# A change to a kernel

A Trainium2 kernel in raw Bass. Each change is traced through the code before it is run; then its result is given, and at the end why.

## The inputs

From the reference program:

~~~python
kernel_name = 'mk_decoder_postln_d1_seqx_r8_2929b8'
~~~

The reference program's inputs, by name, type and shape:

~~~text
x: float32 [2, 256, 128]
ctx_512: float32 [2, 512, 64]
L0_attn_Wq: float32 [128, 128]
L0_attn_bq: float32 [128]
L0_attn_Wk: float32 [8, 128]
L0_attn_Wv: float32 [8, 128]
L0_attn_bv: float32 [8]
L0_attn_Wo: float32 [128, 128]
L0_attn_bo: float32 [128]
L0_xattn_Wk: float32 [128, 128]
L0_xattn_bk: float32 [128]
L0_xattn_Wq: float32 [128, 128]
L0_xattn_bq: float32 [128]
L0_xattn_Wv: float32 [128, 128]
L0_xattn_bv: float32 [128]
L0_xattn_Wck: float32 [64, 128]
L0_xattn_bck: float32 [128]
L0_xattn_Wcq: float32 [128, 128]
L0_xattn_bcq: float32 [128]
L0_xattn_Wcv: float32 [64, 128]
L0_xattn_bcv: float32 [128]
L0_xattn_Wp: float32 [128, 128]
L0_xattn_bp: float32 [128]
L0_ffn_Wg: float32 [8, 128]
L0_ffn_W1: float32 [8, 512, 128]
L0_ffn_b1: float32 [8, 512]
L0_ffn_Wo: float32 [128, 256]
L0_ffn_bo: float32 [128]
~~~

## The kernel

This version passes the check below. Parts that the changes do not touch are left out, as marked.

~~~python
from contextlib import ExitStack
import numpy as np
import concourse.bass as bass
from concourse import mybir
F32 = mybir.dt.float32
BF16 = mybir.dt.bfloat16
U32 = mybir.dt.uint32
ALU = mybir.AluOpType
ACT = mybir.ActivationFunctionType
AX = mybir.AxisListType
P = 128
B, T, C, H, D = 2, 256, 128, 16, 8
TC, CC = 512, 64
E, HF = 8, 256
N = B * T
QT = T // P
SCALE = float(D) ** -0.5
EPS_LN = 1e-5
EPS_TOP = 1e-9
NEG = -1.0e30
HALF = 64
MROW = 48
VD = D + 1
VW = 32
TERMS = ((0, 0), (0, 1), (1, 0), (1, 1), (2, 0), (0, 2))
TERM_RUNS = (((0, 0, 2, 1), (0, 5, 1, 1), (1, 2, 2, 1), (2, 4, 1, 1)),
             ((0, 0, 3, 2), (1, 1, 2, 2), (2, 5, 1, 1)))
PAIRS = H // 2
EVICT = {"kA": "act", "qA": "act", "qB": "act", "kB": "act", "qC": "act", "kC": "act"}
NPT = 8
CROSS_ORDER = ("BC", "CB")
PROJ_BIAS = {"qB": 1, "qC": 2, "kB": 3}
NROW = 4
N_FILL, FILL_FIRST = 8, 5
ORDER = """
K SPLIT.0 SPLIT.1 RS.qA00 RS.qA01 RS.kA0 S.A00 KC S.A00*2 RS.qA11 S.A00 S.A01 K MASK S.A00 S.A01 S.A00 S.A01
S.A00 BSEL S.A00 RS.kA1 S.A01*3 MT.A00 S.A01*2 RS.qA10 MT.A01 S.A11 S.A10 MS.A00 U.A00 S.A10 U.A00 S.A11 S.A10
CLEAR U.A01*2 S.A11 VA U.A01 S.A10 U.A01 S.A10 U.A00 S.A11 U.A00 PV.A01*2 S.A11 S.A10 PV.A00 MS.A01 PV.A00 TY.A0
S.A10 S.A11 KSPLIT YT.00 BIAS WO.00 RS.kC010 RS.kC001 LN.00 S.A10 S.A11 RS.kC111 XT.00 RS.kC000 PROJ.kB0
PROJ.qC0 MT.A10 K RS.kC011 RS.kB00 S.A11 PROJ.qB0 RS.qC01 RS.qC00 MT.A11 S.C01*2 RS.qB00 RS.qB01 S.C01 S.C00
RS.kB01 S.B00 U.A10 S.B00*2 U.A11 S.C00 MS.A10 S.C00 S.B00 U.A10 S.B00 U.A11 S.B01 S.B00 U.A11 S.B00 S.C00
MS.A11 U.A11 S.C00 U.A10 S.B00 S.B01 U.A10 S.C00 MS.B00 PV.A11 S.C00*2 PV.A11 MT.B00 S.C00*2 PV.A10 S.C01 B1
S.B01 PV.A10 S.C00 S.C01 TY.A1 U.B00 S.B01 S.C01 YT.10 U.B00 S.C00 U.B00 S.B01 WO.10 S.B01 S.C01 RS.kC110
RS.kC100 S.B01 S.C00 PV.B00 LN.10 S.B01 S.C00 VC.0 MS.B01 XT.10 S.C01 VC.1 PROJ.qC1 K RS.kC101 MT.B01 S.C00 K
PROJ.qB1 RS.qC10 RS.qC11 S.C00 S.C01 PV.B00 RS.qB11 W1.3 S.C10 U.B01 S.C11 MT.C00 S.C01 U.B00 S.C01 U.B01
S.C10*2 U.B01 S.C01 U.B01 S.C01 PV.B00 S.C01 U.C00 S.C01 PV.B00 S.C11 U.C00 W1.2 S.C10 RS.qB10 S.C10 S.C01
MS.C00 U.C00 PV.B01*2 S.C10 U.C00 S.C10 PV.B01 S.C10 PV.B01 W1.1 MT.C01 U.C00 S.C11*2 W1.0 TY.B0 PROJ.kB1 U.C00
PV.C00*2 U.C00 S.C10*2 PV.C00 RS.kB11 U.C00 S.C10*2 PV.C00*2 S.C10 MS.C01 U.C01 S.C10 PV.C00 U.C01 S.C10 RS.kB10
S.C10 S.C11 U.C01 PV.C00*2 S.C11 U.C01 S.B11 MT.C10 U.C01 S.C11 PV.C01 S.C11 PV.C01 S.C11 U.C01 S.B10 PV.C01
U.C01 S.C11*2 U.C01 PV.C01*2 S.C11 U.C10 S.B10 U.C10 PV.C01 S.C11*2 U.C10 PV.C01*2 S.C11 U.C10 S.C11 U.C10
PV.C10 MS.C10 S.B10*2 U.C10 PV.C10 MS.C11 MT.C11 U.C10 S.B10*2 TY.C0 S.B10*2 U.C10 PV.C10*2 YT.01 U.C11 MS.B10
U.C11 S.B11*2 PV.C10*2 S.B11 U.C11*2 WO.01 PV.C10*2 MT.B10 S.B11*2 U.C11*2 PV.C11*3 S.B11*2 U.C11 MS.B11 U.C11
PV.C11*2 LN.01 PV.C11 XT.01 U.B10 PV.C11 MT.B11 PV.C11 U.B10*2 GATE.0 F.00 F.01 U.B10 U.B11 PV.B10*2 U.B11
PV.B10 U.B11 PV.B10 TY.C1 F.00*2 U.B11 F.01 PV.B11*4 F.00 TY.B1 F.01*2 YT.11 F.01 WO.11 F.00*3 LN.11 F.01*2 F.00
XT.11 GATE.1 F.10 F.01 F.11 GT.00 F.11 OUT.00 F.11*3 GT.01 F.10*2 F.11 F.10*3 OUT.01 F.10*2 F.11*2 GT.10 OUT.10
GT.11 LF.00 LF.01 OUT.11 LF.10 K*2 LF.11 K
"""
def plan():
    runs = {"K": [("K", n) for n in range(N_FILL)]}
    single = [("VA",), ("KC",), ("VC", 0), ("VC", 1), ("B1",)] + [("W1", n) for n in range(E // 2)]
    single += [("CLEAR",), ("MASK",), ("KSPLIT",), ("BIAS",), ("BSEL",)]
    single += [("SPLIT", b) for b in range(B)] + [("PROJ", n, b) for n in ("qB", "kB", "qC") for b in range(B)]
    single += [("RS", n, b, g) for n in ("qA", "qB", "kB", "qC") for b in range(B) for g in range(2)]
    single += [("RS", "kA", b) for b in range(B)] + [("RS", "kC", b, g, j) for b in range(B) for g in range(2) for j in range(2)]
    single += [(k, p, b, g) for k in ("MS", "MT") for p in "ABC" for b in range(B) for g in range(2)]
    single += [("TY", p, b) for p in "ABC" for b in range(B)]
    single += [(k, b, cross) for k in ("YT", "WO", "LN", "XT") for b in range(B) for cross in range(2)]
    single += [("GATE", b) for b in range(B)] + [(k, b, t) for k in ("GT", "OUT", "LF") for b in range(B) for t in range(QT)]
    for s in single:
        runs[s[0] + ("." if s[1:] else "") + "".join(str(x) for x in s[1:])] = [s]
    for b in range(B):
        for p in "ABC":
            for g in range(2):
                name = f"{p}{b}{g}"
                if p == "C":
                    runs["S." + name] = [("S", p, b, g, 2 * n + i, qt) for n in range(4) for qt in range(QT) for i in range(2)]
                else:
                    runs["S." + name] = [("S", p, b, g, h, qt) for h in range(4 if p == "A" else 8) for qt in ((None,) if p == "B" else range(QT))]
                runs["U." + name] = [("U", p, b, g, hh, j) for hh in range(1 if p == "A" else 2) for j in range(0, 4, 2 if p == "B" else 1)]
                runs["PV." + name] = [("PV", p, b, g, hh, kt) for hh in range(1 if p == "A" else 2) for kt in range(4 if p == "C" else 2)]
        for t in range(QT):
            runs[f"F.{b}{t}"] = [("F", b, e, t) for e in range(E)]
    out = []
    for token in ORDER.split():
        name, _, count = token.partition("*")
        for _ in range(int(count or 1)):
            out.append(runs[name].pop(0))
    assert not any(runs.values())
    return out
def build(nc, packs, out):
    steps = plan()
    mb_of = {s[1:4]: n for n, s in enumerate(s for s in steps if s[0] == "MS")}
    unit_of = {s[1:]: n for n, s in enumerate(s for s in steps if s[0] == "U")}
    unit_name = {n: u for u, n in unit_of.items()}
    last_kt = {"A": 1, "B": 1, "C": 3}
    pv_of = {s[1:5]: n for n, s in enumerate(s for s in steps if s[0] == "PV" and s[5] == last_kt[s[1]])}
    unit_pv = {n: pv_of[u[:4]] for u, n in unit_of.items()}
    f_of = {s[1:]: n for n, s in enumerate(s for s in steps if s[0] == "F")}
# ... lines 99 to 102 left out
    with ExitStack() as stack:
        def sb(name, shape, dt=F32):
            return stack.enter_context(nc.sbuf_tensor(name, shape, dt))
        def ps(name, shape):
            return stack.enter_context(nc.psum_tensor(name, shape, F32))
        def sem(name):
            return stack.enter_context(nc.semaphore(name))
# ... lines 110 to 123 left out
        bias_row = sb("bias_row", [P, 6, C])
# ... lines 125 to 127 left out
        bias_col = first[0][:, T + 2 * C + D:]
# ... lines 129 to 142 left out
        v_b = sb("v_b", [P, N // P, H * VD + VW - VD])
        v_c = sb("v_c", [P, B * TC // P, H * VD + VW - VD])
        part = {k: sb(f"part_{k}", [P, 3, N], BF16) for k in ("q", "k", "qC")}
        parts_of = {"qA": part["q"], "kA": part["k"], "qB": part["q"], "kB": part["k"], "qC": part["qC"]}
# ... lines 147 to 149 left out
        left_of = {"qA": left["q"], "qB": left["q"], "kA": left["k"], "kB": left["k"], "qC": val_c}
        b1_stack = sb("b1_stack", [P, 2 * HF], BF16)
        NMB = len(mb_of)
# ... lines 153 to 188 left out
        cleared = {k: sem(f"cleared_{k}") for k in ("kA", "vA", "vB", "vC", "b1")}
        chain_pool, chain_dve = sem("chain_pool"), sem("chain_dve")
        s_bias, s_warm, s_blank = sem("bias_scaled"), sem("warm_made"), sem("blank_made")
        s_parts = {k: sem(f"parts_{k}") for k in (
            "qA0", "kA0", "qA1", "kA1", "qB0", "kB0", "qC0", "qB1", "kB1", "qC1", "kC", "b1")}
# ... lines 194 to 204 left out
        def wait_full(eng, name):
            r, k = filled[name]
            eng.wait_ge(full[r], k + 1)
            return region[r]
        def emptied(ins, name):
            ins.then_inc(free[filled[name][0]], 1)
        def wait_emptied(eng, name):
            r, k = filled[name]
            eng.wait_ge(free[r], k + 1)
        def y_slot(part, b, g):
            return y_sb[:, {"A": 2 * b, "B": 4 - 4 * b, "C": 6 - 4 * b}[part] + g, :]
        def words(t):
            return t.bitcast(F32)
        def rows_of(head):
            return slice(HALF * (head % 2), HALF * (head % 2) + HALF)
        def stacked(s):
            _, name, b = s[:3]
            if name == "kA":
                return [(rows_of(i), k_stack_a[rows_of(i), b, i, :]) for i in range(2)]
            if name == "kC":
                g, j = s[3:]
                return [(slice(0, P), k_stack_c[:, 4 * g + j:4 * g + j + 3:2, b * TC:(b + 1) * TC])]
            pairs = slice(4 * s[3], 4 * s[3] + 4)
            dst = {"kB": k_stack_b, "qA": q_pairs_a, "qB": q_stack["B"], "qC": q_stack["C"]}[name]
            return [(slice(0, P), dst[:, pairs, b * T:(b + 1) * T])]
        def restacked(s, o):
            if s[1] == "kA":
                return o[:, 0:T]
            return o[:].rearrange("p (n q) -> p n q", n=2 if s[1] == "kC" else 4)
        def head_values(v):
            return v[:, 0:H * VD].rearrange("p (h w) -> p h w", w=VD)[:, :, 0:D]
        @block.tensor
        def _(pe):
            def take(r, name):
                if fills[r]:
                    pe.wait_ge(free[r], fills[r])
                filled[name] = (r, fills[r])
                fills[r] += 1
                return region[r]
            def give(ins, name):
                ins.then_inc(full[filled[name][0]], 1)
            turn = {"w": 0, "t": 0}
            def ring(kind, name):
                r = f"{kind}{turn[kind] % 2}"
                turn[kind] += 1
                return take(r, name)
            def select(o, cols, side, j, r, group, values):
                rows = slice(32 * group, 32 * group + 32)
                return nc.tensor.matmul(o[:, cols], sel[rows, side, j, r, :], values[rows, :], start=(r == 0), stop=(r == 2))
            def fill():
                r = f"t{turn['t'] % 2}"
                if fills[r]:
                    pe.wait_ge(free[r], fills[r])
                nc.tensor.matmul(region[r][:, 0:512], blank[:, 0:P], blank[:], start=True, stop=True)
# ... lines 259 to 270 left out
            for s in steps:
                kind = s[0]
                if kind == "S":
                    _, part, b, g, h, qt = s
                    head = 8 * g + h
                    if h == 0 and not qt:
                        wait_emptied(pe, ("RS", "q" + part, b, g))
                        if part == "A":
                            pe.wait_ge(cleared["kA"], 1)
                            wait_emptied(pe, ("RS", "kA", b))
                        elif part == "B":
                            wait_emptied(pe, ("RS", "kB", b, g))
                            pe.wait_ge(s_mask, 1)
                        else:
                            for j in range(2):
                                wait_emptied(pe, ("RS", "kC", b, g, j))
                    o = ring("w", s)
                    q0 = b * T
# ... lines 289 to 292 left out
                    if part == "B":
# ... lines 294 to 297 left out
                        for i in range(2):
                            cols = slice(i * HALF, (i + 1) * HALF)
                            last = nc.tensor.matmul(own[:, :, cols], at_q[half, i, :],
                                                    tri_q[half, None, cols].to_broadcast([HALF, 2, HALF]),
                                                    start=False, stop=(i == 1))
                    elif part == "C":
                        last = nc.tensor.matmul(o[:], q_stack[part][half, pair, q0 + qt * P:q0 + (qt + 1) * P],
                                                k_stack_c[half, pair, b * TC:(b + 1) * TC], start=True, stop=True)
                    give(last, s)
                elif kind == "K":
                    fill()
                elif kind == "VA":
                    o = ring("w", "vA")
                    for i in range(N // P):
                        last = nc.tensor.matmul(o[:, i * D:(i + 1) * D], x0T[i // QT][:, i % QT * P:(i % QT + 1) * P],
                                                w_a[:, 2 * C:2 * C + D], start=True, stop=True)
                    give(last, "vA")
                elif kind == "KC":
                    pe.wait_ge(ld_ctx, 16)
                    o = ring("t", s)
                    for i in range(2):
                        last = nc.tensor.matmul(o[:, i * 512:(i + 1) * 512], wc[:, 0, :],
                                                ctxT[:, i * 512:(i + 1) * 512], start=True, stop=True)
                    give(last, s)
                elif kind == "RS":
                    _, name, b = s[:3]
                    side = 0 if name[0] == "q" else 1
                    pe.wait_ge(s_parts["kC" if name == "kC" else f"{name}{b}"], 3)
                    if name == "kA":
                        o = ring("w", s)
                        for r in range(3):
                            last = select(o, slice(0, T), side, 0, r, 0, parts_of["kA"][:, r, b * T:(b + 1) * T])
                    elif name == "kC":
                        _, _, _, g, j = s
                        o = ring("t", s)
                        for r in range(3):
                            for i in range(2):
                                last = select(o, slice(i * TC, (i + 1) * TC), side, j, r, 2 * g + i,
                                              part_c[:, r, b * TC:(b + 1) * TC])
                    else:
                        g = s[3]
                        o = ring("t", s)
                        for j in range(2):
                            for r in range(3):
                                for i in range(2):
                                    c0 = i * 512 + j * T
                                    last = select(o, slice(c0, c0 + T), side, j, r, 2 * g + i,
                                                  parts_of[name][:, r, b * T:(b + 1) * T])
                    give(last, s)
                elif kind == "VC":
                    pe.wait_ge(ld_ctx, 16)
                    o = ring("t", s)
# ... lines 350 to 353 left out
                    give(last, s)
                elif kind == "MT":
                    mb = mb_of[s[1:4]]
                    pe.wait_ge(s_mpart, mb + 1)
# ... lines 358 to 448 left out
                elif kind == "YT":
                    if s[2]:
                        pe.wait_ge(s_ytok, s[1] + 1)
                    else:
                        wait_emptied(pe, ("TY", "A", s[1]))
                    o = take("m", s)
                    for i in range(QT):
# ... lines 456 to 474 left out
                elif kind == "PROJ":
                    _, name, b = s
                    wait_emptied(pe, ("XT", b, 0))
                    o = ring("w", s)
                    last = nc.tensor.matmul(o[:, 0:T], wx[:, ("qB", "kB", "qC").index(name), :], x1T[:, b * T:(b + 1) * T],
# ... lines 480 to 518 left out
        def _(dve):
            V = nc.vector
            linked = [0]
            def link(ins):
                linked[0] += 1
                ins.then_inc(chain_dve, 1)
                dve.wait_ge(chain_dve, linked[0])
            def split(name, b, o, scale):
                cols = slice(b * T, (b + 1) * T)
                dve.wait_ge(s_parts[f"{name}{b}"], 1)
                return V.scalar_tensor_tensor(out=left_of[name][:, cols], in0=o, scalar=scale, in1=parts_of[name][:, 0, cols],
                                              op0=ALU.mult, op1=ALU.subtract)
            def split_low(name, b, bias):
                cols = slice(b * T, (b + 1) * T)
                done, rest_of = s_parts[f"{name}{b}"], left_of[name][:, cols]
                V.tensor_scalar(parts_of[name][:, 1, cols], rest_of, bias, None, ALU.add).then_inc(done, 1)
                dve.wait_ge(done, 2)
                V.scalar_tensor_tensor(out=parts_of[name][:, 2, cols], in0=rest_of, scalar=bias, in1=parts_of[name][:, 1, cols],
                                       op0=ALU.add, op1=ALU.subtract).then_inc(done, 1)
            def variance(b, tiles):
                for i in tiles:
                    ins = V.bn_stats(stats[:, b, i, :], z[:, b, i, :])
                link(ins)
                for i in tiles:
                    ins = V.bn_aggr(mv[:, b, i, :], stats[:, b, i, :])
                ins.then_inc(s_var, 1)
# ... lines 545 to 550 left out
            for side in range(2):
                for j in range(2):
# ... lines 553 to 558 left out
                    if (side, j) == (1, 0):
                        dve.wait_ge(ld_first, 16)
                        V.tensor_scalar(bias_col[:, 0:3], bias_col[:, 0:3], SCALE, None, ALU.mult).then_inc(s_bias, 1)
            ins.then_inc(s_sel, 1)
            for i in range(2):
                ins = V.tensor_reduce(out=row_ones[:, i:i + 1], in_=ident[:, HALF * i + MROW:HALF * i + MROW + 3],
                                      axis=AX.X, op=ALU.max)
            link(ins)
            V.tensor_tensor(row_ones[:, 2:3], row_ones[:, 0:1], row_ones[:, 1:2], ALU.add).then_inc(s_rows, 1)
            dve.wait_ge(s_bias, 1)
            for s in steps:
# ... lines 570 to 586 left out
                elif kind == "SPLIT":
                    b = s[1]
                    emptied(split("qA", b, wait_full(dve, ("qA", b))[:, 0:T], SCALE), ("qA", b))
                    wait_emptied(dve, ("qA", b))
                    split_low("qA", b, bias_col[:, 0:1])
                    emptied(split("kA", b, wait_full(dve, ("kA", b))[:, 0:T], 1.0), ("kA", b))
                    wait_emptied(dve, ("kA", b))
                    split_low("kA", b, zero[:])
                elif kind == "VA":
                    o = wait_full(dve, "vA")
                    dve.wait_ge(ld_row, 16)
                    dve.wait_ge(cleared["vA"], 1)
                    ins = V.tensor_tensor(v_a[:, :, 0:D], o[:, 0:4 * D].rearrange("p (i d) -> p i d", d=D),
                                          bias_row[:, 0:1, 0:D].to_broadcast([P, 4, D]), ALU.add)
                    emptied(ins, "vA")
                elif kind == "RS" and EVICT[s[1]] == "dve":
                    o = restacked(s, wait_full(dve, s))
                    dve.wait_ge(s_rows, 1)
                    if s[1] == "kA":
                        dve.wait_ge(cleared["kA"], 1)
                    for rows, dst in stacked(s):
                        ins = V.tensor_scalar(dst, o[rows], row_ones[rows, 2:3] if s[1][0] == "k" else zero[rows], None, ALU.add)
                    emptied(ins, s)
                elif kind == "VC":
                    dve.wait_ge(cleared["vC"], 1)
                    dve.wait_ge(ld_row, 16)
                    o = wait_full(dve, s)
                    for i in range(4):
                        ins = V.tensor_tensor(head_values(v_c[:, 4 * s[1] + i, :]),
                                              o[:, i * P:(i + 1) * P].rearrange("p (h d) -> p h d", d=D),
                                              bias_row[:, 2, :].rearrange("p (h d) -> p h d", d=D), ALU.add)
                    emptied(ins, s)
                elif kind == "TY":
                    _, part, b = s
                    o = wait_full(dve, s).rearrange("p (n w) -> p n w", w=VW)
                    link(V.reciprocal(ysum[:], o[:, :, D:D + 1]))
                    dst = ytok[:, b if part == CROSS_ORDER[b][0] or part == "A" else B, :].rearrange("p (n d) -> p n d", d=D)
                    emptied(V.tensor_tensor(dst, o[:, :, 0:D], ysum[:].to_broadcast([P, 32, D]), ALU.mult), s)
                    wait_emptied(dve, s)
                    if part == CROSS_ORDER[b][1]:
                        V.tensor_tensor(ytok[:, b, :], ytok[:, b, :], ytok[:, B, :], ALU.add).then_inc(s_ytok, 1)
                elif kind == "WO":
                    _, b, cross = s
                    o = wait_full(dve, s)
                    dve.wait_ge(s_xres, 1 if not cross else 2 + b)
                    if (b, cross) == (0, 0):
                        dve.wait_ge(s_parts["b1"], 3)
                    ins = V.tensor_tensor(z[:, b, :, :], o[:, 0:T].rearrange("p (i c) -> p i c", c=C),
                                          xpb[:, 2 * b:2 * b + 2, :], ALU.add)
                    emptied(ins, s)
                    wait_emptied(dve, s)
                    variance(b, range(QT))
                elif kind == "PROJ":
                    _, name, b = s
                    o = wait_full(dve, s)
                    if name == "qC":
                        dve.wait_ge(s_parts["kC"], 3)
                    first_op = split(name, b, o[:, 0:T], 1.0 if name == "kB" else SCALE)
                    if name == "qC":
                        link(first_op)
                        dve.wait_ge(cleared["vB"], 1)
                        for i in range(QT):
                            ins = V.tensor_tensor(head_values(v_b[:, 2 * b + i, :]),
                                                  o[:, T + i * C:T + (i + 1) * C].rearrange("p (h d) -> p h d", d=D),
                                                  bias_row[:, 1, :].rearrange("p (h d) -> p h d", d=D), ALU.add)
                        emptied(ins, s)
                    else:
                        emptied(first_op, s)
                        wait_emptied(dve, s)
                    split_low(name, b, bias_col[:, PROJ_BIAS[name]:PROJ_BIAS[name] + 1])
                elif kind == "GATE":
                    b = s[1]
                    t = {k: gate[:, b, n, :, :] for n, k in enumerate(
                        ("logit", "stat", "small", "exp", "score", "top", "index", "weight", "one0", "one1", "comb"))}
                    small = lambda n: t["small"][:, :, n:n + 1]
                    o = wait_full(dve, s)
                    V.tensor_reduce(out=t["stat"][:, :, 0], in_=o[:, 0:QT * E].rearrange("p (i e) -> p i e", e=E),
                                    axis=AX.X, op=ALU.max, negate=True).then_inc(s_lmax, 1)
                    wait_emptied(dve, s)
                    link(V.reciprocal(small(0), t["stat"][:, :, 1:2]))
                    link(V.tensor_tensor(t["score"], t["exp"], small(0).to_broadcast([P, QT, E]), ALU.mult))
                    for i in range(QT):
                        ins = V.max(out=t["top"][:, i, :], in_=t["score"][:, i, :])
                    link(ins)
                    for i in range(QT):
                        ins = V.max_index(gate_i[:, b, i, :], t["top"][:, i, :], t["score"][:, i, :])
                    link(ins)
                    link(V.tensor_copy(t["index"], gate_i[:, b]))
                    link(V.tensor_tensor(small(1), t["top"][:, :, 0:1], t["top"][:, :, 1:2], ALU.add))
                    link(V.tensor_scalar(small(2), small(1), EPS_TOP, None, ALU.add))
                    link(V.reciprocal(small(3), small(2)))
                    link(V.tensor_tensor(t["weight"][:, :, 0:2], t["top"][:, :, 0:2],
                                         small(3).to_broadcast([P, QT, 2]), ALU.mult))
                    link(V.tensor_tensor(small(4), t["weight"][:, :, 0:1], t["weight"][:, :, 1:2], ALU.add))
                    link(V.tensor_scalar(t["weight"][:, :, 2:4], t["weight"][:, :, 0:2], 0.5, None, ALU.mult))
                    for i in range(QT):
# ... lines 683 to 685 left out
                    link(ins)
                    link(V.tensor_tensor(t["comb"], t["one0"], t["one1"], ALU.add))
                elif kind == "F":
                    _, b, e, t = s
# ... lines 690 to 692 left out
                    product = gated[:, n % 2, :]
                    emptied(V.scalar_tensor_tensor(out=product, in0=tanh_b[:, n % 4, :], scalar=1.0, in1=o[:, 0:HF],
                                                   op0=ALU.add, op1=ALU.mult), s)
                    if (e, t) == (1, 0):
                        for i in range(QT):
                            ins = V.scalar_tensor_tensor(out=xpb[:, 2 * b + i, :], in0=bias_row[:, 5, :],
                                                         scalar=gate[:, b, 2, i, 4:5], in1=x2[:, 2 * b + i, :],
                                                         op0=ALU.mult, op1=ALU.add)
# ... lines 701 to 718 left out
        def _(act):
            A = nc.scalar
            act.wait_ge(s_warm, 1)
            A.activation(warm[:], warm[:], ACT.Exp)
            act.wait_ge(s_bias, 1)
            def high(name, full_name, b, scale, bias):
                o = wait_full(act, full_name)
                A.activation(parts_of[name][:, 0, b * T:(b + 1) * T], o[:, 0:T], ACT.Identity, bias=bias,
                             scale=scale).then_inc(s_parts[f"{name}{b}"], 1)
            def high_self(b):
                high("qA", ("qA", b), b, SCALE, bias_col[:, 0:1])
                o = wait_full(act, ("kA", b))
                A.activation(parts_of["kA"][:, 0, b * T:(b + 1) * T], o[:, 0:T], ACT.Copy).then_inc(s_parts[f"kA{b}"], 1)
            for s in steps:
                kind = s[0]
                if kind == "SPLIT":
                    high_self(s[1])
                elif kind == "U":
                    n = unit_of[s[1:]]
                    o = wait_full(act, s)
                    if n >= NPT:
                        act.wait_ge(s_pv, unit_pv[n - NPT] + 1)
                    dst = probs[:, n % NPT, :]
                    if s[1] == "B":
                        ins = A.activation(dst.rearrange("p (i q) -> p i q", i=2)[:, :, 0:T + P],
                                           o.rearrange("p (i q) -> p i q", i=2)[:, :, 0:T + P], ACT.Exp)
                    else:
                        ins = A.activation(dst, o[:], ACT.Exp)
                    emptied(ins, s)
                elif kind == "PV" and s[4:] == (0 if s[1] == "A" else 1, last_kt[s[1]]):
                    part, b, g, hh = s[1:5]
                    act.wait_ge(s_pv, pv_of[s[1:5]] + 1)
                    if (part, b, g) == ("C", 0, 1):
                        act.wait_ge(s_b1, 48)
                    emptied(A.activation(y_slot(part, b, g), region["y"][:], ACT.Copy), ("Y", part, b, g))
                elif kind == "MT":
                    mb = mb_of[s[1:4]]
                    o = wait_full(act, s).bitcast(BF16)
                    if mb >= NROW:
                        act.wait_ge(s_shift[mb - NROW], 32)
                    emptied(A.activation(mrow[:, mb % NROW, :], o[0:24, 0:T], ACT.Copy), s)
                elif kind == "XT":
                    _, b, cross = s
                    o = wait_full(act, s)
                    emptied(A.activation((x2T if cross else x1T)[:, b * T:(b + 1) * T], o[:, 0:T], ACT.Copy), s)
                elif kind == "YT":
                    o = wait_full(act, s)
                    emptied(A.activation(yT[:, s[1], :], o[:, 0:T], ACT.Copy), s)
                elif kind == "GT":
                    o = wait_full(act, s)
                    emptied(A.activation(gT[s[1]][:, s[2], :], o[:, 0:HF], ACT.Copy), s)
                elif kind == "KC":
                    o = wait_full(act, s)
                    A.activation(part_c[:, 0, :], o[:], ACT.Identity, bias=bias_col[:, 4:5]).then_inc(s_parts["kC"], 1)
                    emptied(A.activation(val_c[:], o[:], ACT.Identity, bias=bias_col[:, 4:5]), s)
                elif kind == "RS" and EVICT[s[1]] == "act":
                    o = restacked(s, wait_full(act, s))
                    if s[1][0] == "k":
                        act.wait_ge(s_rows, 1)
                    if s[1] == "kA":
                        act.wait_ge(cleared["kA"], 1)
                    for rows, dst in stacked(s):
                        if s[1][0] == "k":
                            ins = A.activation(dst, o[rows], ACT.Identity, bias=row_ones[rows, 2:3])
                        else:
                            ins = A.activation(dst, o[rows], ACT.Copy)
                    emptied(ins, s)
                elif kind == "PROJ":
                    _, name, b = s
                    high(name, s, b, 1.0 if name == "kB" else SCALE, bias_col[:, PROJ_BIAS[name]:PROJ_BIAS[name] + 1])
                elif kind == "GATE":
                    b = s[1]
                    act.wait_ge(s_lmax, b + 1)
                    o = wait_full(act, s)
                    for i in range(QT):
                        ins = A.activation(gate[:, b, 3, i, :], o[:, i * E:(i + 1) * E], ACT.Exp,
                                           bias=gate[:, b, 1, i, 0:1], accum_out=gate[:, b, 1, i, 1:2])
                    emptied(ins, s)
                elif kind == "F":
                    n = f_of[s[1:]]
                    o = wait_full(act, s)
                    if n >= 4:
                        wait_emptied(act, f_steps[n - 4])
                    A.activation(tanh_b[:, n % 4, :], o[:, HF:2 * HF], ACT.Tanh, scale=0.5).then_inc(s_tanh, 1)
        @block.gpsimd
        def _(pool):
            G = nc.gpsimd
            linked = [0]
            def link(ins):
                linked[0] += 1
                ins.then_inc(chain_pool, 1)
                pool.wait_ge(chain_pool, linked[0])
            def split(val, parts, done):
                link(G.tensor_tensor(val, val, parts[0], ALU.subtract))
                G.tensor_copy(parts[1], val).then_inc(done, 1)
                pool.wait_ge(done, 2)
                G.tensor_tensor(parts[2], val, parts[1], ALU.subtract).then_inc(done, 1)
            def norm(b, tiles, n, dst):
                for i in tiles:
                    ins = G.tensor_scalar(dst[:, i, :], z[:, b, i, :], mv[:, b, i, 0:1], rstd[:, n, i:i + 1],
                                          ALU.subtract, ALU.mult)
                return ins
            link(G.memset(ident[:], 0.0))
# ... lines 822 to 824 left out
            G.affine_select(out=ident_bf[:], in_=ident_bf[:], compare_op=ALU.not_equal, fill=1.0, base=0,
                            pattern=[[-1, P]], channel_multiplier=1).then_inc(s_ident_bf, 1)
            G.memset(v_a[:], 1.0).then_inc(cleared["vA"], 1)
            G.memset(words(k_stack_a[:].rearrange("p b i k -> p (b i k)")), 0.0).then_inc(cleared["kA"], 1)
            G.memset(half_neg[:], -0.5)
            for s in steps:
                kind = s[0]
                if kind == "CLEAR":
                    pool.wait_ge(s_parts["kA0"], 3)
                    for n in range(B * TC // P):
                        ins = G.memset(v_c[:, n, :], 1.0)
                    ins.then_inc(cleared["vC"], 1)
                    G.memset(v_b[:], 1.0).then_inc(cleared["vB"], 1)
                    G.memset(words(b1_stack[:]), 0.0).then_inc(cleared["b1"], 1)
                    for e in range(1, E):
                        ins = G.memset(expert_no[:, e:e + 1], float(e))
                    ins.then_inc(s_small, 1)
                elif kind == "MASK":
# ... lines 843 to 873 left out
                    G.memset(expert_no[:, 0:1], 0.0).then_inc(s_mask, 1)
                elif kind == "KSPLIT":
                    wait_emptied(pool, ("KC",))
                    quarters = [slice(n * T, (n + 1) * T) for n in range(4)]
                    for cols in quarters:
                        ins = G.tensor_tensor(val_c[:, cols], val_c[:, cols], part_c[:, 0, cols], ALU.subtract)
                    link(ins)
                    for cols in quarters:
                        ins = G.tensor_copy(part_c[:, 1, cols], val_c[:, cols])
                    ins.then_inc(s_parts["kC"], 1)
                    pool.wait_ge(s_parts["kC"], 2)
                    for cols in quarters:
                        ins = G.tensor_tensor(part_c[:, 2, cols], val_c[:, cols], part_c[:, 1, cols], ALU.subtract)
                    ins.then_inc(s_parts["kC"], 1)
                elif kind == "BIAS":
                    pool.wait_ge(ld_row, 16)
                    pool.wait_ge(ld_rest, 16)
                    for i in range(N // P):
                        ins = G.tensor_tensor(xpb[:, i, :], x_sb[:, i, :], bias_row[:, 3, :], ALU.add)
                    ins.then_inc(s_xres, 1)
                    pool.wait_ge(ld_b1, 16)
                    G.tensor_copy(b1_part[0], b1_sb).then_inc(s_parts["b1"], 1)
                    pool.wait_ge(s_parts["b1"], 1)
                    split(b1_sb, b1_part, s_parts["b1"])
                elif kind == "BSEL":
                    link(G.memset(words(bias_sel[:].rearrange("p e n -> p (e n)")), 0.0))
                    for r in range(3):
                        ins = G.affine_select(out=bias_sel[0:3 * E], in_=bias_sel[0:3 * E], compare_op=ALU.not_equal, fill=1.0,
                                              base=-8 * r, pattern=[[-1, E], [0, P]], channel_multiplier=1)
                        if r < 2:
                            link(ins)
                    ins.then_inc(s_bsel, 1)
                elif kind in ("WO", "OUT"):
                    n, b = var_of[s], s[1]
                    pool.wait_ge(s_var, n + 1)
                    i = slice(s[2], s[2] + 1) if kind == "OUT" else slice(0, QT)
                    link(G.tensor_scalar(rstd[:, n, i], mv[:, b, i, 1], EPS_LN, None, ALU.add))
                    link(G.tensor_tensor(rstd[:, n, i], rstd[:, n, i], half_neg[:, i], ALU.pow))
                elif kind == "LN":
                    _, b, cross = s
                    norm(b, range(QT), var_of[("WO", b, cross)], (x2 if cross else x1)[:, 2 * b:2 * b + 2, :]).then_inc(s_xn, 1)
                elif kind == "LF":
                    _, b, t = s
                    norm(b, range(t, t + 1), var_of[("OUT", b, t)], fin[:, 2 * b:2 * b + 2, :]).then_inc(s_fin, 1)
                elif kind == "MS":
                    _, part, b, g = s
                    mb = mb_of[s[1:4]]
                    if part == "B":
                        pool.wait_ge(s_joined, joined_of[(part, b, g)] + 1)
                    else:
                        wait_emptied(pool, ("S", part, b, g, 3 if part == "A" else 7, QT - 1))
                    rest_of = (mneg[:, mb, 2:0:-1, :] if part == "B" else mneg[:, mb, 0:2, :]).rearrange("p a (i n) -> p a i n", i=2)
                    link(G.tensor_copy(mpart[:, mb, :, :, 0, :], rest_of))
                    link(G.tensor_tensor(rest_of, rest_of, mpart[:, mb, :, :, 0, :], ALU.subtract))
                    link(G.tensor_copy(mpart[:, mb, :, :, 1, :], rest_of))
                    G.tensor_tensor(mpart[:, mb, :, :, 2, :], rest_of, mpart[:, mb, :, :, 1, :],
                                    ALU.subtract).then_inc(s_mpart, 1)
                elif kind == "XT" and not s[2]:
                    b = s[1]
                    pool.wait_ge(s_xn, xt_of[(b, 0)] + 1)
                    for i in range(QT):
                        ins = G.tensor_tensor(xpb[:, 2 * b + i, :], x1[:, 2 * b + i, :], bias_row[:, 4, :], ALU.add)
                    ins.then_inc(s_xres, 1)
        @block.sync
        def _(sp):
            sp.dma_start(first[0][:], packs["first_0"]).then_inc(ld_first, 16)
            sp.dma_start(first[1][:], packs["first_1"]).then_inc(ld_second, 16)
            sp.dma_start(ctx_pack, packs["ctx"]).then_inc(ld_ctx, 16)
            sp.dma_start(bias_row[:].rearrange("p n c -> p (n c)"), packs["rows"].partition_broadcast(P)).then_inc(ld_row, 16)
            sp.dma_start(rest[:], packs["rest"]).then_inc(ld_rest, 16)
            sp.dma_start(b1_sb, packs["b1"]).then_inc(ld_b1, 16)
            stored = 0
            for s in steps:
# ... lines 947 to 959 left out
                elif kind == "B1":
                    sp.wait_ge(cleared["b1"], 1)
                    for r in range(3):
                        sp.wait_ge(s_parts["b1"], r + 1)
                        sp.dma_start(b1_stack[E * r:E * r + E, :], b1_part[r]).then_inc(s_b1, 16)
                elif kind == "W1":
# ... lines 966 to 973 left out
def kernel(**inputs):
# ... lines 975 to 985 left out
    packs = {
        "first_0": [xT[:, 0], i["L0_attn_Wq"].T[:, order], _np.tile(i["L0_attn_Wk"].T, H), i["L0_attn_Wv"].T,
# ... lines 988 to 1001 left out
    aps = {k: nc.dram_tensor(f"in_{k}", a.shape, _mybir.dt.from_np(a.dtype), kind="ExternalInput").ap()
           for k, a in packs.items()}
    out = nc.dram_tensor("out_0", (B, T, C), _mybir.dt.float32, kind="ExternalOutput").ap()
# ... lines 1005 to 1008 left out
~~~

## The check

Each version is built for the chip and then run in the instruction-level simulator with its race detector on. The run must end, and the outputs must be finite and agree with the reference within bounds. A version can fail by a data race, a semaphore race, a deadlock, NaN or inf, wrong values, a read of memory that it has not written, or a refusal by the build. The simulator fills memory that was never written with NaN and refuses most reads of bytes that still belong to an earlier tile.

## Change 1, to the kernel above

~~~diff
--- before.py
+++ after.py
@@ -322,7 +322,7 @@
                 elif kind == "RS":
                     _, name, b = s[:3]
                     side = 0 if name[0] == "q" else 1
-                    pe.wait_ge(s_parts["kC" if name == "kC" else f"{name}{b}"], 3)
+                    pe.wait_ge(s_parts["kC" if name == "kC" else f"{name}{b}"], 4 if name == "qC" else 3)
                     if name == "kA":
                         o = ring("w", s)
                         for r in range(3):
@@ -636,24 +636,16 @@
                     emptied(ins, s)
                     wait_emptied(dve, s)
                     variance(b, range(QT))
-                elif kind == "PROJ":
-                    _, name, b = s
+                elif kind == "PROJ" and s[1] == "qC":
+                    b = s[2]
                     o = wait_full(dve, s)
-                    if name == "qC":
-                        dve.wait_ge(s_parts["kC"], 3)
-                    first_op = split(name, b, o[:, 0:T], 1.0 if name == "kB" else SCALE)
-                    if name == "qC":
-                        link(first_op)
-                        dve.wait_ge(cleared["vB"], 1)
-                        for i in range(QT):
-                            ins = V.tensor_tensor(head_values(v_b[:, 2 * b + i, :]),
-                                                  o[:, T + i * C:T + (i + 1) * C].rearrange("p (h d) -> p h d", d=D),
-                                                  bias_row[:, 1, :].rearrange("p (h d) -> p h d", d=D), ALU.add)
-                        emptied(ins, s)
-                    else:
-                        emptied(first_op, s)
-                        wait_emptied(dve, s)
-                    split_low(name, b, bias_col[:, PROJ_BIAS[name]:PROJ_BIAS[name] + 1])
+                    dve.wait_ge(s_parts[f"qC{b}"], 2)
+                    dve.wait_ge(cleared["vB"], 1)
+                    for i in range(QT):
+                        ins = V.tensor_tensor(head_values(v_b[:, 2 * b + i, :]),
+                                              o[:, T + i * C:T + (i + 1) * C].rearrange("p (h d) -> p h d", d=D),
+                                              bias_row[:, 1, :].rearrange("p (h d) -> p h d", d=D), ALU.add)
+                    emptied(ins, s)
                 elif kind == "GATE":
                     b = s[1]
                     t = {k: gate[:, b, n, :, :] for n, k in enumerate(
@@ -785,7 +777,17 @@
                     emptied(ins, s)
                 elif kind == "PROJ":
                     _, name, b = s
-                    high(name, s, b, 1.0 if name == "kB" else SCALE, bias_col[:, PROJ_BIAS[name]:PROJ_BIAS[name] + 1])
+                    scale, bias = 1.0 if name == "kB" else SCALE, bias_col[:, PROJ_BIAS[name]:PROJ_BIAS[name] + 1]
+                    cols, o = slice(b * T, (b + 1) * T), wait_full(act, s)
+                    if name == "qC":
+                        act.wait_ge(s_parts["kC"], 3)
+                    A.activation(left_of[name][:, cols], o[:, 0:T], ACT.Identity, bias=bias,
+                                 scale=scale).then_inc(s_parts[f"{name}{b}"], 1)
+                    ins = A.activation(parts_of[name][:, 0, cols], o[:, 0:T], ACT.Identity, bias=bias, scale=scale)
+                    if name == "qC":
+                        ins.then_inc(s_parts["qC%d" % b], 1)
+                    else:
+                        emptied(ins, s)
                 elif kind == "GATE":
                     b = s[1]
                     act.wait_ge(s_lmax, b + 1)
@@ -903,6 +905,18 @@
                         if r < 2:
                             link(ins)
                     ins.then_inc(s_bsel, 1)
+                elif kind == "PROJ":
+                    _, name, b = s
+                    cols, done = slice(b * T, (b + 1) * T), s_parts[f"{name}{b}"]
+                    val, parts = left_of[name][:, cols], parts_of[name][:, :, cols]
+                    high_done = 2 if name == "qC" else 1
+                    pool.wait_ge(done, high_done)
+                    if name != "qC":
+                        wait_emptied(pool, s)
+                    link(G.tensor_tensor(val, val, parts[:, 0, :], ALU.subtract))
+                    G.tensor_copy(parts[:, 1, :], val).then_inc(done, 1)
+                    pool.wait_ge(done, high_done + 1)
+                    G.tensor_tensor(parts[:, 2, :], val, parts[:, 1, :], ALU.subtract).then_inc(done, 1)
                 elif kind in ("WO", "OUT"):
                     n, b = var_of[s], s[1]
                     pool.wait_ge(s_var, n + 1)
~~~

### Trace

1. The hunks in order, without judgement.
 - PE, `RS`: the wait on `s_parts` becomes 4 for `qC` and stays 3 for the other names.
 - DVE, `PROJ`: the branch now takes only `qC`. It writes the value columns of `v_b` from PSUM after `s_parts["qC{b}"]` reaches 2. `split`, `split_low`, one `link` and the DVE wait on `s_parts["kC"]` go.
 - ACT, `PROJ`: two activations read `o[:, 0:T]`. The first writes `left_of[name]`, the second `parts_of[name][:, 0]`. ACT frees the slot for `qB`/`kB`. For `qC` it adds two increments, after a wait on `kC`.
 - Pool, new `PROJ` branch before `WO`/`OUT`: it waits on `s_parts[name b]`, waits on the freed slot for non-`qC`, then writes `val` in place and parts 1 and 2.

2. Counts on `s_parts`, run by hand. `qB0`: ACT's first activation gives 1, Pool's `tensor_copy` gives 2, and Pool's last subtract gives 3. PE waits for 3. `qC0`: ACT gives 1 and 2, Pool waits for 2, the copy gives 3, Pool waits for 3, and the last subtract gives 4. PE waits for 4. `kC` and `kA` keep 3. The increments form one ordered line for each semaphore, so the counts close.

3. Slot release. For `qB`/`kB`, ACT's second activation does `emptied(ins, s)` once. For `qC`, DVE does it once after its last `v_b` add. One fill meets one `free` increment in each case. Can DVE free the `qC` slot while ACT still reads it? DVE waits for `qC{b}` at 2, and the second increment sits on ACT's last read of the slot. That same wait keeps ACT and DVE off the same bank, which the Trainium skill's PSUM page calls a collision even for two reads.

4. Reuse of `left["q"]`. ACT now overwrites the columns that DVE's `split_low("qA", b, ...)` read. DVE's last read raises `s_parts["qA0"]` to 3. PE waits for that at `RS.qA00`, long before `PROJ.qB0` fills its slot, and ACT waits for that fill. The tensor engine page states that matmuls complete in program order, so the `RS.qA` reads of the old parts are over too. `left["k"]` goes the same way through `RS.kA0`. For `qC`, `left_of` is `val_c`, which Pool's `KSPLIT` reads. ACT's `wait_ge(s_parts["kC"], 3)` comes before the write. No race here.

5. Arithmetic and operands. Old: rest = o*scale - part0, then bias added. New: val = o*scale + bias, part0 is its bf16 rounding, and part1 and part2 hold what remains. The sum is the same value. Pool touches only SBUF (`val`, `parts`), so the ban on PSUM for that engine is kept. The subtract in place is linked before the copy reads it, and the copy's increment is awaited before the last subtract. The declaration of `left` is left out, so its dtype is not visible.

6. Now the placement of the new Pool waits. Every engine walks `steps` in the same order. Is every wait of an engine on something at the same step or earlier? If PE waits for work that Pool does at a later step, then whatever Pool must finish first matters. PE's `MT` has `mb = mb_of[s[1:4]]` and `pe.wait_ge(s_mpart, mb + 1)`. The printed increment of `s_mpart` is at Pool's `MS`, on its last subtract.

7. `ORDER` shows that `MT` can come before its own `MS`: "MT.A00 S.A01*2 RS.qA10 MT.A01 S.A11 S.A10 MS.A00". For A00 nothing between them makes Pool wait on later PE work: Pool reaches `MS.A00`, waits for the last `S.A00` to be emptied, and PE has already issued it. So the schedule uses forward waits on Pool, harmless while Pool's branches in the gap are free of PE.

8. A later pair is A10. The text runs: "PROJ.kB0 PROJ.qC0 MT.A10 K RS.kC011 RS.kB00 S.A11 PROJ.qB0 RS.qC01 RS.qC00 MT.A11 S.C01*2 ... S.B00 U.A10 S.B00*2 U.A11 S.C00 MS.A10". `MS` steps in order are A00, A01, A10, A11, so `mb_of` for A10 is 2, and PE at `MT.A10` waits for `s_mpart` at 3. Before `MS.A10`, Pool has passed only `MS.A00` and `MS.A01`, so the value is 2.

9. Pool's path from there. It handles `PROJ.kB0` and `PROJ.qC0`. PE filled both before `MT.A10`, and ACT can empty or process them, so these clear. `K` and `RS` have no Pool branch. Then comes `PROJ.qB0`, which in the kernel before the change had no Pool branch at all. It now executes `pool.wait_ge(done, high_done)` with `done = s_parts["qB0"]` and `high_done = 1`.

10. Who raises `qB0`? Only ACT's first activation at `PROJ.qB0`, after `wait_full(act, s)`. That needs `full` from PE's projection matmul for `PROJ.qB0`. In PE's stream this stands after `MT.A10`, whose wait is still unmet. PE's sequencer is held in its own program order, so the matmul is never reached.

11. Can another path raise `s_mpart` to 3? Only printed Pool code under `MS` raises it, and the third one lies behind `PROJ.qB0` in Pool's order. Lines 843 to 873 (`MASK`) are left out, but an extra increment there would break the meaning of `mb + 1`. The `MT` wait carries no condition in the printed lines. The cycle is PE `MT.A10` → Pool `MS.A10` → Pool `PROJ.qB0` → ACT `PROJ.qB0` → PE `PROJ.qB0`, which follows `MT.A10`.

12. Is the wait for A10 perhaps reachable only after S data that PE lacks? The eighth `S.A10` step stands at "LN.00 S.A10", before `MT.A10`, so the kernel before the change could run `MS.A10` early on Pool and release PE. That freedom is what the new branch removes. `MT.A11` (before `MS.A11`) comes after `PROJ.qB0` and would not add a second cycle with it.

13. ACT's new wait on `kC` at 3 for `PROJ.qC0`: Pool's `KSPLIT` precedes it and hangs on nothing later, and ACT already depends on it through `RS.kC010`. No cycle comes from that line.

14. Weighing: counts, slot releases, overwrites and arithmetic hold on the printed lines. The cycle of step 11 does not depend on timing, and it is met before any output is stored. The forecast is a deadlock, with PE held at `MT.A10` and Pool at `PROJ.qB0`.

Verdict before the run: it deadlocks (chance of passing: 3 in 100).

### Result

The version deadlocked.

~~~text
DeadlockException: Deadlock detected!
simulate(): machine quiescent with 18 timeline(s) still parked — deadlock:
  core 0 I-1955: parked on SemWait { wait: SyncWait { sync_type: semaphore, id: 100, ant_name: Some("full_w0"), wait_mode: sem_ge_imm, wait_value: Some(20), wait_reg: None }, receive_overhead_ns: 7 }
  core 0 I-2597: parked on SemWait { wait: SyncWait { sync_type: semaphore, id: 105, ant_name: Some("full_m"), wait_mode: sem_ge_imm, wait_value: Some(7), wait_reg: None }, receive_overhead_ns: 8 }
  core 0 I-3191: parked on SemWait { wait: SyncWait { sync_type: semaphore, id: 140, ant_name: Some("parts_qB0"), wait_mode: sem_ge_imm, wait_value: Some(1), wait_reg: None }, receive_overhead_ns: 8 }
[cut]
~~~

## Trying a fix

Step 11 found it: `parts_qB0` at 1 is Pool's `PROJ.qB0` wait; `full_w0` at 20 and `full_m` at 7 are likely starved consumers; the rest is cut. `PROJ.kB1`, between `MT.C01` and `MS.C01`, repeats the cycle. Each `MS` must precede its `MT`.

~~~diff
--- before.py
+++ after.py
@@ -38,6 +38,6 @@
 CLEAR U.A01*2 S.A11 VA U.A01 S.A10 U.A01 S.A10 U.A00 S.A11 U.A00 PV.A01*2 S.A11 S.A10 PV.A00 MS.A01 PV.A00 TY.A0
 S.A10 S.A11 KSPLIT YT.00 BIAS WO.00 RS.kC010 RS.kC001 LN.00 S.A10 S.A11 RS.kC111 XT.00 RS.kC000 PROJ.kB0
-PROJ.qC0 MT.A10 K RS.kC011 RS.kB00 S.A11 PROJ.qB0 RS.qC01 RS.qC00 MT.A11 S.C01*2 RS.qB00 RS.qB01 S.C01 S.C00
-RS.kB01 S.B00 U.A10 S.B00*2 U.A11 S.C00 MS.A10 S.C00 S.B00 U.A10 S.B00 U.A11 S.B01 S.B00 U.A11 S.B00 S.C00
+PROJ.qC0 MS.A10 MT.A10 K RS.kC011 RS.kB00 S.A11 PROJ.qB0 RS.qC01 RS.qC00 MT.A11 S.C01*2 RS.qB00 RS.qB01 S.C01 S.C00
+RS.kB01 S.B00 U.A10 S.B00*2 U.A11 S.C00 S.C00 S.B00 U.A10 S.B00 U.A11 S.B01 S.B00 U.A11 S.B00 S.C00
 MS.A11 U.A11 S.C00 U.A10 S.B00 S.B01 U.A10 S.C00 MS.B00 PV.A11 S.C00*2 PV.A11 MT.B00 S.C00*2 PV.A10 S.C01 B1
 S.B01 PV.A10 S.C00 S.C01 TY.A1 U.B00 S.B01 S.C01 YT.10 U.B00 S.C00 U.B00 S.B01 WO.10 S.B01 S.C01 RS.kC110
@@ -45,6 +45,6 @@
 PROJ.qB1 RS.qC10 RS.qC11 S.C00 S.C01 PV.B00 RS.qB11 W1.3 S.C10 U.B01 S.C11 MT.C00 S.C01 U.B00 S.C01 U.B01
 S.C10*2 U.B01 S.C01 U.B01 S.C01 PV.B00 S.C01 U.C00 S.C01 PV.B00 S.C11 U.C00 W1.2 S.C10 RS.qB10 S.C10 S.C01
-MS.C00 U.C00 PV.B01*2 S.C10 U.C00 S.C10 PV.B01 S.C10 PV.B01 W1.1 MT.C01 U.C00 S.C11*2 W1.0 TY.B0 PROJ.kB1 U.C00
-PV.C00*2 U.C00 S.C10*2 PV.C00 RS.kB11 U.C00 S.C10*2 PV.C00*2 S.C10 MS.C01 U.C01 S.C10 PV.C00 U.C01 S.C10 RS.kB10
+MS.C00 U.C00 PV.B01*2 S.C10 U.C00 S.C10 PV.B01 S.C10 PV.B01 W1.1 MS.C01 MT.C01 U.C00 S.C11*2 W1.0 TY.B0 PROJ.kB1 U.C00
+PV.C00*2 U.C00 S.C10*2 PV.C00 RS.kB11 U.C00 S.C10*2 PV.C00*2 S.C10 U.C01 S.C10 PV.C00 U.C01 S.C10 RS.kB10
 S.C10 S.C11 U.C01 PV.C00*2 S.C11 U.C01 S.B11 MT.C10 U.C01 S.C11 PV.C01 S.C11 PV.C01 S.C11 U.C01 S.B10 PV.C01
 U.C01 S.C11*2 U.C01 PV.C01*2 S.C11 U.C10 S.B10 U.C10 PV.C01 S.C11*2 U.C10 PV.C01*2 S.C11 U.C10 S.C11 U.C10
~~~

The eighth `S.A10` and sixteenth `S.C01` precede the new places, so Pool can finish each `MS` without later PE work. The order of the `MS` steps, and so `mb_of`, is unchanged. No other `PROJ` lies between an `MT` and its later `MS`. What remains is a race that the deadlock hid, or a left-out branch that depends on the place of `MS`; the printed waits make both unlikely. Chance of passing: 85 in 100.

The patched version passed the check.

The pass confirms the two `ORDER` moves together, not on a chip; no run tested the `MS.C01` move alone. They cure the fault and keep the whole change. The cause's "Each `MS` must precede its `MT`" is too wide: `MT.A00`, `MT.A01`, `MT.A11`, `MT.C00` and `MT.C10` still precede theirs, with no `PROJ` between. The printed `wait_full` fits `full_w0` and `full_m` as waits of starved consumers; which steps they belong to rests on left-out lines.

## Why change 1 failed

The rule is program order with blocking waits, and it comes from the code: a wait on a later step of another engine is safe only while that engine can finish the step without later work of the waiter, directly or through other engines. Before the change Pool had no wait at `PROJ`, so it ran ahead to `MS.A10` and released PE. A chip would hang too: the Trainium skill's page on debugging hangs lists an unsatisfiable set of semaphore waits as a cause.

The trace in hindsight. The forecast was right, and by the real cause; steps 8 to 11 decided it. The trace stopped short of the same pattern at `MT.C01`, `PROJ.kB1`, `MS.C01`, which no run showed on its own. Step 11 leaned on the left-out `MASK` lines 843 to 873 adding no increment to `s_mpart`; the results fit that. The patched version moves only two `ORDER` tokens, so counts, slot releases and arithmetic pass the check as the change wrote them.

To carry over. When work moves to another engine, list each place in the shared step order where some engine waits for a later step of that engine, and check that no newly added wait that it meets before finishing that step needs, directly or through other engines, work that the waiter does after its own wait.
